# A change to a kernel

A Trainium2 kernel in raw Bass. Each change is traced through the code before it is run; then its result is given, and at the end why.

## The inputs

From the reference program:

~~~python
kernel_name = 'mk_perceiver_d2_seqx_r4_96bbb4'
~~~

The reference program's inputs, by name, type and shape:

~~~text
x: float32 [8, 64, 256]
ctx_768: float32 [8, 1601, 192]
L0_xattn_Wq: float32 [256, 512]
L0_xattn_Wk: float32 [192, 512]
L0_xattn_Wv: float32 [192, 512]
L0_xattn_Wout: float32 [512, 256]
L0_xattn_bout: float32 [256]
L0_attn_P_Q: float32 [256, 256]
L0_attn_P_K: float32 [256, 256]
L0_attn_P_V: float32 [256, 256]
L0_attn_P_O: float32 [256, 256]
L0_ffn_w1: float32 [256, 1024]
L0_ffn_b1: float32 [1024]
L0_ffn_w2: float32 [1024, 256]
L0_ffn_b2: float32 [256]
L1_xattn_Wq: float32 [256, 1024]
L1_xattn_Wk: float32 [192, 1024]
L1_xattn_Wv: float32 [192, 1024]
L1_xattn_Wo: float32 [1024, 256]
L1_xattn_bo: float32 [256]
L1_attn_w_qkv: float32 [768, 256]
L1_attn_b_qkv: float32 [768]
L1_attn_ln_gamma: float32 [256]
L1_attn_ln_beta: float32 [256]
L1_ffn_gate_w: float32 [256, 64]
L1_ffn_shared_gate_w: float32 [256, 1]
L1_ffn_shared_gate_up_w: float32 [256, 1024]
L1_ffn_shared_down_w: float32 [512, 256]
L1_ffn_expert_gate_up_w: float32 [64, 256, 256]
L1_ffn_expert_down_w: float32 [64, 128, 256]
~~~

## The kernel

This version passes the check below. Parts that the changes do not touch are left out, as marked.

~~~python
from contextlib import ExitStack
import numpy as np
import concourse.bass as bass
from concourse import mybir
F32 = mybir.dt.float32
F16 = mybir.dt.float16
BF16 = mybir.dt.bfloat16
ALU = mybir.AluOpType
ACT = mybir.ActivationFunctionType
AXX = mybir.AxisListType.X
P = 128
B, S, D = 8, 64, 256
T = B * S
NT = T // P
NK = 1601
CD = 192
C0, C1 = 128, 64
KT = (NK + P - 1) // P
KL = NK - (KT - 1) * P
NH = 16
DK = D // NH
FF = 1024
E, IE, ISH = 64, 128, 512
TOPK, CAPACITY = 8, 128
EPS = 1e-5
ROUND = 1.5 * 2.0 ** 23
PHASES = 6
def rope_tables():
    freq = np.float32(10000.0) ** (-np.arange(0, DK, 2, dtype=np.float32) / np.float32(DK))
    ang = np.arange(S, dtype=np.float32)[:, None] * freq.astype(np.float32)[None, :]
    cos, sin = np.cos(ang).astype(np.float32), np.sin(ang).astype(np.float32)
    c = np.zeros((DK, S), np.float32)
    s = np.zeros((DK, S), np.float32)
    c[0::2], c[1::2] = cos.T, cos.T
    s[0::2], s[1::2] = -sin.T, sin.T
    return np.tile(c, (P // DK, 1)), np.tile(s, (P // DK, 1))
def perceiver(nc, a, out):
    with ExitStack() as ctx:
        def sb(name, floats, dt=F32):
            return ctx.enter_context(nc.sbuf_tensor(name, [P, floats], dt))
        def sem(name):
            return ctx.enter_context(nc.semaphore(name))
        X_ = sb("X", NT * D)
        X = X_[:, :].rearrange("p (t d) -> p t d", t=NT)
        xnT_ = sb("xnT", 2 * T)
        xnT = xnT_[:, :].rearrange("p (k n) -> p k n", k=2)
        QA = sb("QA", 8 * B * P)
        QB = sb("QB", 8 * B * P)
        A = sb("A", 8 * T)
        CX = sb("CX", 2 * 3 * 1602, F16)
        CR = sb("CR", 2 * KT * 386, F16)
# ... lines 52 to 55 left out
        PT = sb("PT", 2 * KT * P, F16)
        On = sb("On", CD)
        WVO = sb("WVO", 4096)
        WQK = sb("WQK", 4096)
# ... lines 60 to 64 left out
        mask16 = sb("mask16", S, BF16)
        one16 = sb("one16", P, BF16)
        small = sb("small", 512)
        PS = ctx.enter_context(nc.psum_tensor("PS", [P, 8, 512], F32))
        XN = Pr[:, 0:NT * D].rearrange("p (t d) -> p t d", t=NT)
        stats = small[:, 0:24].rearrange("p (t s) -> p t s", t=NT)
        mv = small[:, 24:32].rearrange("p (t s) -> p t s", t=NT)
        std = small[:, 32:36]
        rstd = small[:, 36:40]
        bias_x0, bias_f, bias_x1 = (bias_rows[:, i * D:(i + 1) * D] for i in range(3))
        eps_c = small[:, 40:41]
        nmax = small[:, 42:44]
        rden = small[:, 44:45]
        b1_c = small[:, 48:56]
        gel0 = small[:, 56:57]
        gel1 = small[:, 57:58]
        s_ident = sem("s_ident")
        s_const = sem("s_const")
        s_x = sem("s_x")
        s_memset = sem("s_memset")
        vch = sem("vch")
        ach = sem("ach")
        gch = sem("gch")
        count = {"v": 0, "a": 0, "g": 0}
        def vlink(eng, ins):
            count["v"] += 1
            ins.then_inc(vch, 1)
            eng.wait_ge(vch, count["v"])
        def glink(eng, ins):
            count["g"] += 1
            ins.then_inc(gch, 1)
            eng.wait_ge(gch, count["g"])
        LN = {k: sem(f"ln_{k}") for k in ("var", "std", "xn", "T", "xnT")}
        NORMS = {n: (NT * (i + (i > 4)), NT * i) for i, n in enumerate(("l0x", "l0a", "l0f", "l1x", "l1a", "l1m"))}
        def ln_steps(rounds):
            return [[(k, n - k) for k in range(rounds + 1) if 0 <= n - k < NT] for n in range(NT + rounds)]
        def ln_variance_count(rounds):
            order = [kt for step in ln_steps(rounds) for kt in step if kt[0] < rounds]
            return {kt: n + 1 for n, kt in enumerate(order)}
        def ln_vector(v, n, finish=None, affine=None):
            z, (before, _) = LN, NORMS[n]
            rounds = 2 if affine else 1
            count_of = ln_variance_count(rounds)
            def moments(t, src):
                vlink(v, v.bn_stats(stats[:, t, :], src))
                v.bn_aggr(mv[:, t, :], stats[:, t, :]).then_inc(z["var"], 1)
            for k, t in [kt for step in ln_steps(rounds) for kt in step]:
                if k == 0:
                    if finish:
# ... lines 114 to 122 left out
                elif affine:
# ... lines 124 to 127 left out
                    v.scalar_tensor_tensor(out=XN[:, t, :], in0=XN[:, t, :], scalar=rstd[:, t:t + 1], in1=beta,
                                           op0=ALU.mult, op1=ALU.add).then_inc(z["xn"], 1)
                else:
                    v.tensor_scalar(XN[:, t, :], X[:, t, :], mv[:, t, 0:1], rstd[:, t:t + 1],
                                    ALU.subtract, ALU.mult).then_inc(z["xn"], 1)
        def ln_scalar(s, n, rounds=1):
            z, (before, tiles) = LN, NORMS[n]
            count_of = ln_variance_count(rounds)
            def store(t):
                s.wait_ge(z["T"], tiles + t + 1)
                s.copy(xnT[:, :, t * P:(t + 1) * P],
                       PS[:, 6 + t % 2, 0:2 * P].rearrange("p (k n) -> p k n", k=2)).then_inc(z["xnT"], 1)
            for m, step in enumerate(ln_steps(rounds)):
                for k, t in step:
                    if k < rounds:
                        s.wait_ge(z["var"], before + count_of[k, t])
                        s.activation(std[:, t:t + 1], mv[:, t, 1:2], ACT.Sqrt, bias=eps_c).then_inc(z["std"], 1)
                if m > rounds:
                    store(m - rounds - 1)
            store(NT - 1)
        def ln_tensor(pe, n):
            z, tiles = LN, NORMS[n][1]
            if n == "l0x":
                pe.wait_ge(s_ident, 16)
            for t in range(NT):
                pe.wait_ge(z["xn"], tiles + t + 1)
                if t >= 2:
                    pe.wait_ge(z["xnT"], tiles + t - 1)
                for k in range(2):
                    i = pe.transpose(PS[:, 6 + t % 2, k * P:(k + 1) * P], XN[:, t, k * P:(k + 1) * P], ident[:, :])
                i.then_inc(z["T"], 1)
            pe.wait_ge(z["xnT"], tiles + NT)
        class Cross:
            def __init__(self, n, heads, g0):
# ... lines 162 to 202 left out
        def raw_loads(sp, L, batches):
            for b in batches:
                g = L.g0 + b
                if g:
                    sp.wait_ge(L.prep if b else L0.prep, 3 * (b or B))
                sp.dma_start(raw0[:, 0:NK], a["ctxT"][b, 0:C0, :]).then_inc(L.raw, 16)
                sp.dma_start(raw1[0:C1, 0:NK], a["ctxT"][b, C0:CD, :]).then_inc(L.raw, 16)
                sp.dma_start(raw1[C1:P, 0:NK], a["ctxT"][b, C0:CD, :]).then_inc(L.raw, 16)
                sp.dma_start(rawR[:, 0:(KT - 1) * CD].rearrange("p (t c) -> p t c", c=CD),
                             a["ctx"][b, 0:(KT - 1) * P, :].rearrange("(t p) c -> p t c", p=P)).then_inc(L.raw, 16)
                sp.dma_start(rawR[0:KL, (KT - 1) * CD:], a["ctx"][b, (KT - 1) * P:, :]).then_inc(L.raw, 16)
        def cx_of(par):
            return CX[:, par * 3 * 1602:(par + 1) * 3 * 1602].rearrange("p (s n) -> p s n", s=3)
        def cr_of(par):
            return CR[:, par * KT * 386:(par + 1) * KT * 386].rearrange("p (t n) -> p t n", t=KT)
        def context_head(v, L, b, par, n):
# ... lines 219 to 231 left out
            i.then_inc(L.cast, 1)
        def context_rests(g_, L, batches):
            for b in batches:
                cx, cr = cx_of((L.g0 + b) % 2), cr_of((L.g0 + b) % 2)
                if b or L.g0:
                    g_.wait_ge(L.prep if b else L0.prep, 3 * (b or B))
                g_.wait_ge(L.cast, 3 * b + 1)
                g_.tensor_tensor(cx[:, 1, 0:NK], raw0[:, 0:NK], cx[:, 0, 0:NK], ALU.subtract).then_inc(L.prep, 1)
                g_.wait_ge(L.prep, 3 * b + 1)
                g_.wait_ge(L.cast, 3 * b + 2)
                g_.tensor_tensor(cx[C1:P, 2, 0:NK], raw1[C1:P, 0:NK], cx[C1:P, 2, 0:NK], ALU.subtract)\
                    .then_inc(L.prep, 1)
                g_.wait_ge(L.prep, 3 * b + 2)
                g_.wait_ge(L.cast, 3 * b + 3)
                g_.tensor_tensor(cr[:, :, CD + 1:2 * CD + 1], rawR[:, :].rearrange("p (t c) -> p t c", c=CD),
                                 cr[:, :, 0:CD], ALU.subtract).then_inc(L.prep, 1)
        def queries_tensor(pe, L):
            pe.wait_ge(L.wqk, 48)
# ... lines 250 to 266 left out
        def queries_scalar(s, L):
            for j in range(L.np):
                s.wait_ge(L.q, j + 1)
                s.activation(L.xq[:, j, :], PS[:, j % 2, :], ACT.Copy, scale=0.125).then_inc(L.qT, 1)
            for h in range(L.heads):
                for c, q6 in ((0, L.qa6), (1, L.qb6)):
                    s.wait_ge(L.w, 2 * h + c + 1)
                    s.copy(q6[:, :, h // 2, 0, h % 2, :],
                           PS[:, 2 + 2 * (h % 2) + c, :].rearrange("p (b q) -> p b q", b=B)).then_inc(L.wA, 1)
        def queries_vector(v, L):
            for h in range(L.heads):
                for c, q6 in ((0, L.qa6), (1, L.qb6)):
                    v.wait_ge(L.wA, 2 * h + c + 1)
                    v.tensor_tensor(q6[:, :, h // 2, 1, h % 2, :],
                                    PS[:, 2 + 2 * (h % 2) + c, :].rearrange("p (b q) -> p b q", b=B),
                                    q6[:, :, h // 2, 0, h % 2, :], ALU.subtract).then_inc(L.wV, 1)
        CH = [(0, 512), (512, 512), (1024, 512), (1536, NK - 1536)]
        PSf = PS[:, :, :].rearrange("p b n -> p (b n)")
        scores_ps = PSf[:, 0:NK]
        pv_ps = PS[:, 7, 0:2 * CD + 1]
        HGR = [(0, 4, 4, 0), (4, 8, 5, 0), (8, 12, 6, 0), (12, 13, 4, 256)]
        PASSES = 5
# ... lines 289 to 303 left out
        def transposes(pe, L, u, parity, k):
            pr = Pr[:, parity * 1602:parity * 1602 + NK]
            lo, hi, bank, col = HGR[k]
            for t in range(lo, hi):
                w = min(P, NK - t * P)
                i = pe.transpose(PS[0:w, bank, col + (t - lo) * P:col + (t - lo + 1) * P],
                                 pr[:, t * P:t * P + w], ident[:, :])
            i.then_inc(L.tr, 1)
        def turn_result(pe, L, u):
            pe.wait_ge(L.on, u + 1)
            pe.transpose(PS[:, 4, 0:P], On[:, 0:C0], ident[:, :])
            pe.transpose(PS[0:C1, 4, P:2 * P], On[:, C0:CD], ident[:, :]).then_inc(L.otr, 1)
        pt = PT[:, :].rearrange("p (s t q) -> p s t q", s=2, t=KT)
        def attend(pe, L, u, par, k):
            cr = cr_of(par)
            lo, hi, _, _ = HGR[k]
            pe.wait_ge(L.rest, 4 * u + k + 1)
            for t in range(lo, hi):
                w = min(P, NK - t * P)
                pe.matmul(pv_ps, pt[0:w, 0, t, :], cr[0:w, t, 0:2 * CD + 1], start=(t == 0), stop=False)
                i = pe.matmul(pv_ps[:, 0:CD + 1], pt[0:w, 1, t, :], cr[0:w, t, 0:CD + 1],
                              start=False, stop=(t == KT - 1))
            if k == 3:
                i.then_inc(L.pv, 1)
        def turn_most(pe, L, u, parity, prev):
            if prev:
                pe.wait_ge(L.rest, 4 * u)
                pe.wait_ge(L.oT, u - 1)
            pe.wait_ge(L.exp, 2 * u + 1)
            transposes(pe, L, u, parity, 0)
            transposes(pe, L, u, parity, 1)
            pe.wait_ge(L.exp, 2 * u + 2)
            transposes(pe, L, u, parity, 2)
        def turn_last(pe, L, u, parity, prev):
            pe.wait_ge(L.rest, 4 * u + 1)
            if prev:
                turn_result(pe, L, u - 1)
            transposes(pe, L, u, parity, 3)
        def unit_scalar_exp(s, L, u, parity):
            s.wait_ge(L.nmax, u + 1)
            if not isinstance(u, int) or u > 1:
                s.wait_ge(L.tr, 4 * (u - 1))
            for lo, hi in ((0, 1024), (1024, NK)):
                s.activation(Pr[:, parity * 1602 + lo:parity * 1602 + hi], PSf[:, lo:hi], ACT.Exp,
                             bias=nmax[:, parity:parity + 1]).then_inc(L.exp, 1)
        def unit_scalar_heads(s, L, u):
            if not isinstance(u, int) or u > 0:
                s.wait_ge(L.pv, u)
            for k, (lo, hi, bank, col) in enumerate(HGR):
                s.wait_ge(L.tr, 4 * u + k + 1)
                w = P if k < 3 else KL
                s.copy(pt[0:w, 0, lo:hi, :], PS[0:w, bank, col:col + (hi - lo) * P].rearrange("p (t q) -> p t q", q=P))\
                    .then_inc(L.head, 1)
        def unit_vector_max(v, L, u, parity):
            v.wait_ge(L.scores, u + 1)
            v.tensor_reduce(nmax[:, parity:parity + 1], scores_ps, AXX, ALU.max, negate=True).then_inc(L.nmax, 1)
        def unit_vector_rests(v, L, u):
            for k, (lo, hi, bank, col) in enumerate(HGR):
                v.wait_ge(L.head, 4 * u + k + 1)
                w = P if k < 3 else KL
                v.tensor_tensor(pt[0:w, 1, lo:hi, :], PS[0:w, bank, col:col + (hi - lo) * P].rearrange("p (t q) -> p t q", q=P),
                                pt[0:w, 0, lo:hi, :], ALU.subtract).then_inc(L.rest, 1)
        def store_result(v, L, u):
            v.wait_ge(L.otr, u + 1)
            v.tensor_copy(L.oa[:, u, :], PS[:, 4, 0:P])
            v.tensor_copy(L.ob[:, u, :], PS[0:C1, 4, P:2 * P]).then_inc(L.oT, 1)
        def normalise(v, L, u):
            v.wait_ge(L.pv, u + 1)
            v.reciprocal(rden, pv_ps[:, CD:CD + 1]).then_inc(L.yx, 1)
            if not isinstance(u, int) or u > 0:
                v.wait_ge(L.otr, u)
            v.wait_ge(L.yx, 2 * u + 1)
            v.tensor_scalar(On[:, :], pv_ps[:, CD + 1:], rden, None, ALU.mult).then_inc(L.yx, 1)
            v.wait_ge(L.yx, 2 * u + 2)
            v.scalar_tensor_tensor(out=On[:, :], in0=pv_ps[:, 0:CD], scalar=rden, in1=On[:, :],
                                   op0=ALU.mult, op1=ALU.add).then_inc(L.on, 1)
        PAIRS = B // 2
        def over_batch_pairs(eng, first, body):
            with eng.Fori(first, PAIRS - 1) as i:
                body(i * 2, False)
            body(B - 2, True)
# ... lines 385 to 409 left out
        def units_scalar(s, L):
            n = L.np
            unit_scalar_exp(s, L, 0, 0)
            def pair(b, last):
                for s_ in range(2 * n):
                    u = b * n + s_
                    unit_scalar_heads(s, L, u)
                    if s_ < 2 * n - 1 or not last:
                        unit_scalar_exp(s, L, u + 1, (s_ + 1) % 2)
            pair(0, False)
            over_batch_pairs(s, 1, pair)
# ... lines 421 to 458 left out
        def project_scalar(s, L):
            for j in range(L.np):
                s.wait_ge(L.av, j + 1)
                s.copy(L.xq[:, j, :], PS[:, j % 2, :]).then_inc(L.ao, 1)
        def project_vector(v, L):
            v.wait_ge(L.bias, 16)
            row_ = bias_x1 if L.g0 else bias_x0
            for t in range(NT):
                i = v.tensor_tensor(X[:, t, :], X[:, t, :], row_, ALU.add)
            vlink(v, i)
        def project_finish(L):
            def finish(v, t):
                v.wait_ge(L.y, t + 1)
                return v.tensor_tensor(X[:, t, :], PS[:, 2 + t, 0:D], X[:, t, :], ALU.add)
            return finish
# ... lines 474 to 477 left out
        def cross_loads_qk(sp, L, w):
            sp.dma_start(L.wq, w["wq"].rearrange("(k p) n -> p k n", p=P)).then_inc(L.wqk, 16)
            wk = w["wkT"].rearrange("(j p) c -> p j c", p=P)
            sp.dma_start(L.wk[:, :, 0:CD], wk).then_inc(L.wqk, 16)
            sp.dma_start(L.wk[:, :, CD:256], wk[:, :, C0:CD]).then_inc(L.wqk, 16)
        def cross_loads_vo(sp, L, w):
            sp.dma_start(L.wv[:, 0, :], w["wv"][0:C0, :]).then_inc(L.wvo, 16)
            sp.dma_start(L.wv[0:C1, 1, :], w["wv"][C0:CD, :]).then_inc(L.wvo, 16)
            sp.dma_start(L.wo, w["wo"].rearrange("(j p) n -> p j n", p=P)).then_inc(L.wvo, 16)
        QT = A[:, 0:2 * T].rearrange("p (f n) -> p f n", f=2)
        KB = A[:, 2 * T:6 * T].rearrange("p (f e n) -> p f e n", f=2, e=2)
        OT = A[:, 6 * T:8 * T].rearrange("p (f n) -> p f n", f=2)
# ... lines 490 to 495 left out
        NG = 8
# ... lines 497 to 518 left out
        WA = QA[:, 4096:4096 + 6 * 512].rearrange("p (w k n) -> p w k n", w=6, k=2)
        WB = WQK[:, 0:6 * D].rearrange("p (k w n) -> p w k n", k=2, w=3)
        SA = Self("l0a", True, WA)
        SB = Self("l1a", False, WB)
# ... lines 523 to 525 left out
        def block_of(n):
            return blk[:, (n + 2) % 6, :]
# ... lines 528 to 551 left out
            def attend_of(n):
                f, g = n // 4, n % 4
                pe.wait_ge(L.te, n + 1)
                if n == 0:
                    pe.wait_ge(L.ve, 8)
                for b in range(B):
                    i = pe.matmul(PS[32 * g:32 * g + 32, 6 + f, b * S:(b + 1) * S],
                                  Vb[:, b, f * P + 32 * g:f * P + 32 * g + 32],
                                  PTs[:, g, b // 2, (b % 2) * S:(b % 2 + 1) * S], start=True, stop=True)
                i.then_inc(L.o, 1)
# ... lines 562 to 602 left out
        def self_scalar(s, L):
            for f in range(2):
# ... lines 605 to 609 left out
                else:
                    s.wait_ge(L.p, 2 * f + 1)
                    s.wait_ge(L.wl, 32)
                    s.activation(QT[:, f, :], PS[:, 4 + 2 * f, :], ACT.Identity, bias=b_c[:, f:f + 1]).then_inc(L.qt, 1)
            def exponentials(n):
                s.wait_ge(L.m, n + 1)
                s.activation(block_of(n), block_of(n), ACT.Exp, scale=0.25).then_inc(L.ex, 1)
            def store_turned(n):
                s.wait_ge(L.t, n + 1)
                if n >= 4:
                    s.wait_ge(L.o, n - 3)
                s.copy(PTs[:, n % 4, :, :], PS[:, 4 + n % 2, :].rearrange("p (t q) -> p t q", t=NT)).then_inc(L.te, 1)
            def store_output(f):
                s.wait_ge(L.o, 4 * f + 4)
                if L.rope:
                    s.copy(OT[:, f, :], PS[:, 6 + f, :]).then_inc(L.oe, 1)
                else:
                    s.activation(OT[:, f, :], PS[:, 6 + f, :], ACT.Identity, bias=b_c[:, 4 + f:5 + f]).then_inc(L.oe, 1)
            for n in range(4):
                exponentials(n)
# ... lines 630 to 647 left out
        def by_batch(ap):
            return ap.rearrange("p (b q) -> p b q", b=B)
        def over(ap, shape, axis):
            return ap.unsqueeze(axis).to_broadcast(shape)
        PARTS = ((0, 1), (2, 3), (4, 5), (0, 1))
        def self_vector(v, L):
            if L.rope:
# ... lines 655 to 657 left out
                for n in range(4):
                    if n == 3:
                        v.wait_ge(L.sum, 1)
                    for i, table in enumerate((cosT, sinT)):
                        v.wait_ge(L.p, 2 * n + i + 1)
                        v.tensor_tensor(by_batch(blk[:, PARTS[n][i], :]), by_batch(PS[:, 2 * n + i, :]),
                                        over(table[:, :], [P, B, S], 1), ALU.mult).then_inc(L.pe, 1)
            else:
                v.wait_ge(L.wl, 32)
# ... lines 667 to 669 left out
                for f in range(2):
                    v.wait_ge(L.p, 2 * f + 2)
                    for e in range(2):
                        v.tensor_scalar(KB[:, f, e, :], PS[:, 5 + 2 * f, :], eo[:, e:e + 1], b_eo[:, e, f:f + 1],
                                        ALU.mult, ALU.add).then_inc(L.kb, 1)
            def less_maxima(n):
                sc = PS[:, n % 4, :].rearrange("p (h k) -> p h k", k=S)
                v.wait_ge(L.s, n + 1)
                vlink(v, v.tensor_reduce(smx[:, n % 4, :], sc, AXX, ALU.max))
                if L.rope and n == 2:
                    v.wait_ge(L.sum, 3)
                if n >= 6:
                    v.wait_ge(L.t, n - 5)
                v.tensor_tensor(block_of(n).rearrange("p (h k) -> p h k", k=S), sc,
                                over(smx[:, n % 4, :], [P, 8, S], 2), ALU.subtract).then_inc(L.m, 1)
            def sums(n):
                v.wait_ge(L.ex, n + 1)
                if n >= 4:
                    v.wait_ge(L.pn, n - 3)
                vlink(v, v.tensor_reduce(ssm[:, n % 4, :], block_of(n).rearrange("p (h k) -> p h k", k=S), AXX, ALU.add))
                v.reciprocal(ssm[:, n % 4, :], ssm[:, n % 4, :]).then_inc(L.rs, 1)
            for n in range(NG + 1):
                if n < NG:
                    less_maxima(n)
                if n:
                    sums(n - 1)
        def self_gpsimd(g, L, cross):
            g.wait_ge(cross.av, cross.np)
            g.memset(Vb_, 0.0).then_inc(L.vz, 1)
            if L.rope:
                for n in range(4):
                    g.wait_ge(L.pe, 2 * n + 2)
                    one, two = (blk[:, i, :] for i in PARTS[n])
                    i = g.tensor_tensor(one if n % 2 else QT[:, n // 2, :], one, two, ALU.add)
                    i.then_inc(L.sum, 1)
            for n in range(NG):
                g.wait_ge(L.rs, n + 1)
                p3 = block_of(n).rearrange("p (h k) -> p h k", k=S)
                g.tensor_tensor(p3, p3, over(ssm[:, n % 4, :], [P, 8, S], 2), ALU.mult).then_inc(L.pn, 1)
        def self_finish(L):
            def finish(v, t):
                v.wait_ge(L.y, t + 1)
                return v.tensor_tensor(X[:, t, :], PS[:, t, 0:D], X[:, t, :], ALU.add)
            return finish
        W1 = QB[:, 4096:6144].rearrange("p (k n) -> p k n", k=2)
        W2 = QB[:, 6144:8192].rearrange("p (f n) -> p f n", f=8)
        NF = FF // P
        fb = QA[:, 0:8 * T].rearrange("p (i n) -> p i n", i=8)
        for k in ("f_w", "f_bias", "f_b1", "f_h", "f_a", "f_v", "f_g", "f_n", "f_u", "f_o"):
            LN[k] = sem(k)
        STEP = ROUND * 64
        def ffn_tensor(pe):
            pe.wait_ge(LN["f_w"], 48)
            def up(f):
                if f >= 2:
                    pe.wait_ge(LN["f_a"], f - 1)
                for k in range(2):
                    i = pe.matmul(PS[:, f % 2, :], W1[:, k, f * P:(f + 1) * P], xnT[:, k, :],
                                  start=(k == 0), stop=(k == 1))
                i.then_inc(LN["f_h"], 1)
            up(0)
            for f in range(NF):
                if f + 1 < NF:
                    up(f + 1)
                pe.wait_ge(LN["f_n"], f + 1)
                for t in range(NT):
                    i = pe.matmul(PS[:, 2 + t, 0:D], fb[:, 6 + f % 2, t * P:(t + 1) * P], W2[:, f, :],
                                  start=(f == 0), stop=(f == NF - 1))
                i.then_inc(LN["f_u"], 1)
        def ffn_scalar(s):
            s.wait_ge(LN["f_b1"], 1)
            for f in range(NF):
                s.wait_ge(LN["f_h"], f + 1)
                if f >= 1:
                    s.wait_ge(LN["f_n"], f)
                s.activation(fb[:, 0, :], PS[:, f % 2, :], ACT.Identity, bias=b1_c[:, f:f + 1], scale=256.0)\
                    .then_inc(LN["f_a"], 1)
                s.wait_ge(LN["f_v"], f + 1)
                s.activation(fb[:, 3, :], fb[:, 2, :], ACT.Gelu, bias=gel0, scale=2.0 ** -8)
                s.activation(fb[:, 4, :], fb[:, 2, :], ACT.Gelu, bias=gel1, scale=2.0 ** -8).then_inc(LN["f_g"], 1)
        def ffn_vector(v):
            v.wait_ge(LN["f_w"], 48)
            v.tensor_scalar(b1_c, b1_c, 256.0, None, ALU.mult).then_inc(LN["f_b1"], 1)
            v.wait_ge(LN["f_bias"], 16)
            vlink(v, v.tensor_scalar(bias_f, bias_f, 256.0, None, ALU.mult))
            for f in range(NF):
                v.wait_ge(LN["f_a"], f + 1)
                vlink(v, v.tensor_scalar(fb[:, 0, :], fb[:, 0, :], ROUND, ROUND, ALU.add, ALU.subtract))
                vlink(v, v.tensor_scalar(fb[:, 1, :], fb[:, 0, :], -1024.0, 1024.0, ALU.max, ALU.min))
                v.tensor_scalar(fb[:, 2, :], fb[:, 1, :], -31.5, STEP, ALU.add, ALU.add).then_inc(LN["f_v"], 1)
                v.wait_ge(LN["f_v"], f + 1)
                vlink(v, v.scalar_tensor_tensor(out=fb[:, 1, :], in0=fb[:, 2, :], scalar=STEP, in1=fb[:, 1, :],
                                                op0=ALU.subtract, op1=ALU.subtract))
                v.wait_ge(LN["f_g"], f + 1)
                vlink(v, v.tensor_tensor(fb[:, 4, :], fb[:, 3, :], fb[:, 4, :], ALU.subtract))
                vlink(v, v.scalar_tensor_tensor(out=fb[:, 4, :], in0=fb[:, 4, :], scalar=4.0, in1=fb[:, 1, :],
                                                op0=ALU.mult, op1=ALU.mult))
                vlink(v, v.scalar_tensor_tensor(out=fb[:, 4, :], in0=fb[:, 3, :], scalar=256.0, in1=fb[:, 4, :],
                                                op0=ALU.mult, op1=ALU.add))
                vlink(v, v.tensor_scalar(fb[:, 4, :], fb[:, 4, :], ROUND, ROUND + 1024.0, ALU.add, ALU.subtract))
                if f >= 2:
                    v.wait_ge(LN["f_u"], f - 1)
                v.scalar_tensor_tensor(out=fb[:, 6 + f % 2, :], in0=fb[:, 0, :], scalar=1024.0, in1=fb[:, 4, :],
                                       op0=ALU.max, op1=ALU.add).then_inc(LN["f_n"], 1)
        def ffn_finish(v, t):
            v.wait_ge(LN["f_u"], NF)
            z = fb[:, 0, 0:D]
            vlink(v, v.tensor_tensor(z, PS[:, 2 + t, 0:D], bias_f, ALU.add))
            vlink(v, v.tensor_scalar(z, z, ROUND, ROUND, ALU.add, ALU.subtract))
            return v.scalar_tensor_tensor(out=X[:, t, :], in0=z, scalar=1.0 / 256, in1=X[:, t, :],
                                          op0=ALU.mult, op1=ALU.add)
        NS = 8
        slot = QA[:, 0:NS * 768].rearrange("p (s w) -> p s w", s=NS)
        wsh = WQK[:, 1536:3584].rearrange("p (k n) -> p k n", k=2)
        wdn = rawR[:, 0:4 * D].rearrange("p (c n) -> p c n", c=4)
        wrt = rawR[:, 1024:1024 + 2 * 65].rearrange("p (k n) -> p k n", k=2)
        tri = rawR[:, 1280:1280 + 2 * P].rearrange("p (i n) -> p i n", i=2)
        hsh = QB[:, 1024:1024 + 4 * T].rearrange("p (c n) -> p c n", c=4)
        sg = QB[:, 3072:3072 + 2 * T].rearrange("p (i n) -> p i n", i=2)
        wthl = QB[:, 4096:4096 + NT * E].bitcast(F16).rearrange("p (t e s) -> p t e s", t=NT, s=2)
        posm = QB[:, 4352:4352 + NT * E].rearrange("p (t e) -> p t e", t=NT)
        xh = PT[:, 0:NT * D].rearrange("p (t d) -> p t d", t=NT)
        xl = PT[:, NT * D:2 * NT * D].rearrange("p (t d) -> p t d", t=NT)
        iota = rawR[:, 1536:1600].bitcast(F16)
        id16 = rawR[:, 1600:1664].bitcast(F16)
        hf = rawR[:, 1664:1920].rearrange("p (i n) -> p i n", i=2)
        oh = raw0[:, 0:512].bitcast(F16).rearrange("p (i t n) -> p i t n", i=2, t=NT)
        oht = raw0[:, 512:1536].bitcast(F16).rearrange("p (i n) -> p i n", i=4)
        xg = raw1[:, 0:512].bitcast(F16).rearrange("p (i s k n) -> p i s k n", i=2, s=2, k=2)
        sl = raw1[:, 512:768].rearrange("p (i n) -> p i n", i=2)
        hh = raw1[:, 768:1024].bitcast(F16).rearrange("p (i s n) -> p i s n", i=2, s=2)
# ... lines 801 to 857 left out
        def router_scalar(s):
            s.wait_ge(LN["m_rm"], 1)
            for t in range(NT):
                i = s.activation(lg[:, t, :], PS[:, 0, t * P:t * P + E], ACT.Exp, bias=rm[:, t:t + 1])
            i.then_inc(LN["m_re"], 1)
            s.activation(sgm, PS[:, 0, :].rearrange("p (t e) -> p t e", t=NT)[:, :, E], ACT.Sigmoid)\
                .then_inc(LN["m_re"], 1)
            for c in range(4):
                s.wait_ge(LN["m_sh"], c + 1)
                if c >= 2:
                    s.wait_ge(LN["m_hs"], c - 1)
                s.activation(sg[:, c % 2, :], PS[:, 2, :], ACT.Silu).then_inc(LN["m_sg"], 1)
        def router_vector(v):
            v.wait_ge(LN["m_r"], 1)
            lp = PS[:, 0, :].rearrange("p (t e) -> p t e", t=NT)[:, :, 0:E]
            v.tensor_reduce(rm, lp, AXX, ALU.max, negate=True).then_inc(LN["m_rm"], 1)
            v.tensor_copy(xh, XN).then_inc(LN["m_xh"], 1)
            for c in range(4):
                v.wait_ge(LN["m_sg"], c + 1)
                v.tensor_tensor(hsh[:, c, :], PS[:, 3, :], sg[:, c % 2, :], ALU.mult).then_inc(LN["m_hs"], 1)
            v.wait_ge(LN["m_re"], 1)
            vlink(v, v.tensor_reduce(rs, lg, AXX, ALU.add))
# ... lines 880 to 886 left out
            vlink(v, i)
            v.tensor_scalar(sel, sel, 0.0, None, ALU.is_lt).then_inc(LN["m_sel"], 1)
            vlink(v, v.tensor_reduce(rs, top, AXX, ALU.add))
            vlink(v, v.reciprocal(rs, rs))
# ... lines 891 to 897 left out
            vlink(v, v.scalar_tensor_tensor(out=posm, in0=pos, scalar=1.0, in1=sel, op0=ALU.add, op1=ALU.mult))
            v.tensor_scalar(posm, posm, -1.0, None, ALU.add).then_inc(LN["m_wt"], 1)
            vlink(v, v.tensor_tensor(wt, wt, sel, ALU.mult))
            vlink(v, v.tensor_copy(wthl[:, :, :, 0], wt))
            v.tensor_tensor(wthl[:, :, :, 1], wt, wthl[:, :, :, 0], ALU.subtract).then_inc(LN["m_wt"], 1)
            v.wait_ge(LN["m_re"], 2)
            for t in range(NT):
                v.wait_ge(LN["m_ys"], t + 1)
                v.scalar_tensor_tensor(out=X[:, t, :], in0=PS[:, 4 + t, 0:D], scalar=sgm[:, t:t + 1], in1=X[:, t, :],
                                       op0=ALU.mult, op1=ALU.add).then_inc(LN["m_yd"], 1)
        def after(eng, sm, n):
            if not isinstance(n, int) or n > 0:
                eng.wait_ge(sm, n)
# ... lines 911 to 928 left out
        def expert_gate_up(pe, e, n):
            w = wh[:, n % 4, :, 0:512].rearrange("p s (k f) -> p s k f", k=2)
            after(pe, e_xg, e + 1)
            after(pe, e_split, e + 1)
            after(pe, e_hf, e - 1)
            for h in range(2):
                for n_, (a_, b_, k) in enumerate([(a_, b_, k) for a_, b_ in ((0, 0), (0, 1), (1, 0)) for k in range(2)]):
                    i = pe.matmul(PS[:, 2 + n % 2, h * P:(h + 1) * P], w[:, a_, k, h * P:(h + 1) * P],
                                  xg[:, n % 2, b_, k, :], start=(n_ == 0), stop=(n_ == 5))
            i.then_inc(e_gu, 1)
        def expert_down(pe, e, n):
            after(pe, e_hl, e + 1)
            after(pe, e_ol, e)
            for n_, (a_, b_) in enumerate(((0, 0), (0, 1), (1, 0))):
                i = pe.matmul(PS[:, 5, 0:D], hh[:, n % 2, a_, :], wh[:, n % 4, b_, 512:768],
                              start=(n_ == 0), stop=(n_ == 2))
            i.then_inc(e_out, 1)
        def expert_combine(pe, e, n):
            after(pe, e_ol, e + 1)
            for t in range(NT):
                for m in range(2):
                    i = pe.matmul(PS[:, 6 + t // 2, (t % 2) * D:(t % 2 + 1) * D], oht[:, n % 4, t * P:(t + 1) * P],
                                  oo[:, n % 2, m, :], start=(isinstance(e, int) and e == 0 and t % 2 == 0 and m == 0),
                                  stop=(isinstance(e, int) and e == E - 1), skip_group_check=True)
            i.then_inc(e_comb, 1)
        def experts(eng, step):
            for e in range(-3, NS):
                step(e, e % NS)
            with eng.Fori(1, E // NS - 1) as c:
                for n in range(NS):
                    step(c * NS + n, n)
            for n in range(NS):
                step(E - NS + n, n)
        def is_expert(e):
            return not isinstance(e, int) or 0 <= e < E
# ... lines 964 to 967 left out
            def step(e, n):
                if is_expert(e + 1):
                    expert_gate_up(pe, e + 1, (n + 1) % NS)
                if is_expert(e):
                    expert_down(pe, e, n)
                if is_expert(e + 2):
                    expert_turn_and_gather(pe, e + 2, (n + 2) % NS)
                if is_expert(e - 1):
                    expert_combine(pe, e - 1, (n - 1) % NS)
            experts(pe, step)
            expert_combine(pe, E - 1, NS - 1)
        def experts_scalar(s):
            s.wait_ge(LN["m_xl"], 1)
            def step(e, n):
# ... lines 982 to 991 left out
                if is_expert(e + 3):
                    k = (n + 3) % NS
                    c = (e + 3 - k) // NS if isinstance(e, int) else None
                    s.wait_ge(e_w[k], 32 * (c + 1) if c is not None else (e + (3 - k + NS)) * (32 // NS))
                    after(s, e_out, e)
                    s.copy(wh[:, (n + 3) % 4, 0, :], slot[:, k, :]).then_inc(e_cast, 1)
# ... lines 998 to 1002 left out
        def experts_vector(v):
            def step(e, n):
                if is_expert(e + 1):
                    m = (n + 1) % 2
                    after(v, e_silu, e + 2)
                    after(v, e_hl, e)
                    v.tensor_tensor(hf[:, m, :], PS[:, 2 + m, P:2 * P], sl[:, m, :], ALU.mult).then_inc(e_hf, 1)
                    after(v, e_out, e)
                    after(v, e_hf, e + 2)
                    v.tensor_copy(hh[:, m, 0, :], hf[:, m, :]).then_inc(e_hh, 1)
                    after(v, e_hh, e + 2)
                    v.tensor_tensor(hh[:, m, 1, :], hf[:, m, :], hh[:, m, 0, :], ALU.subtract).then_inc(e_hl, 1)
                if is_expert(e):
                    after(v, e_ohi, e + 1)
                    v.scalar_tensor_tensor(out=oo[:, n % 2, 1, :], in0=PS[:, 5, 0:D], scalar=wsl[:, n % 4:n % 4 + 1],
                                           in1=oo[:, n % 2, 0, :], op0=ALU.mult, op1=ALU.subtract).then_inc(e_ol, 1)
                if is_expert(e + 2):
                    k = (n + 2) % 4
# ... lines 1021 to 1036 left out
        def experts_gpsimd(g):
            g.wait_ge(LN["m_xh"], 1)
            g.tensor_tensor(xl, XN, xh, ALU.subtract).then_inc(LN["m_xl"], 1)
            g.wait_ge(LN["m_xl"], 1)
            def step(e, n):
                if is_expert(e + 3):
                    after(g, e_cast, e + 4)
                    after(g, e_split, e + 3)
                    g.tensor_tensor(wh[:, (n + 3) % 4, 1, :], slot[:, (n + 3) % NS, :], wh[:, (n + 3) % 4, 0, :],
                                    ALU.subtract).then_inc(e_split, 1)
            experts(g, step)
        def experts_sync(sp):
            def load(e, n):
                after(sp, e_split, e - NS + 1)
                gu = a["L1_ffn_expert_gate_up_w"]
                dn = a["L1_ffn_expert_down_w"]
                ge = gu[bass.ds(e, 1)] if not isinstance(e, int) else gu[e:e + 1]
                de = dn[bass.ds(e, 1)] if not isinstance(e, int) else dn[e:e + 1]
                sp.dma_start(slot[:, n, 0:512].rearrange("p (k f) -> p k f", k=2),
                             ge.rearrange("o (k p) f -> p (o k) f", p=P)).then_inc(e_w[n], 16)
                sp.dma_start(slot[:, n, 512:768], de.rearrange("o p f -> p (o f)")).then_inc(e_w[n], 16)
# ... lines 1058 to 1067 left out
        def row(ap):
            return ap.rearrange("(o n) -> o n", o=1).to_broadcast([P, D])
        @block.sync
        def _(sp):
# ... lines 1072 to 1082 left out
            cross_loads_vo(sp, L0, w0)
            sp.dma_start(bias_x0, row(a["L0_xattn_bout"])).then_inc(L0.bias, 16)
            sp.dma_start(bias_f, row(a["L0_ffn_b2"])).then_inc(LN["f_bias"], 16)
            sp.dma_start(bias_x1, row(a["L1_xattn_bo"])).then_inc(L1.bias, 16)
            for n, k in enumerate(("PQT", "PQsT", "PKT", "PKsT", "PVT", "POT")):
                sp.dma_start(WA[:, n, :, :], a["L0_attn_" + k].rearrange("(k p) n -> p k n", p=P)).then_inc(SA.wl, 16)
            sp.dma_start(W1, a["L0_ffn_w1"].rearrange("(k p) n -> p k n", p=P)).then_inc(LN["f_w"], 16)
            sp.dma_start(W2, a["L0_ffn_w2"].rearrange("(f p) n -> p f n", p=P)).then_inc(LN["f_w"], 16)
            sp.dma_start(b1_c, a["L0_ffn_b1_cols"]).then_inc(LN["f_w"], 16)
            sp.dma_start(b_c, a["L1_attn_b_cols"]).then_inc(SB.wl, 16)
            if PHASES > 3:
# ... lines 1094 to 1109 left out
                    sp.dma_start(wdn, a["L1_ffn_shared_down_w"].rearrange("(c p) n -> p c n", p=P)).then_inc(LN["m_w"], 16)
                    sp.dma_start(wrt, a["L1_ffn_gates"].rearrange("(k p) n -> p k n", p=P)).then_inc(LN["m_w"], 16)
                    sp.dma_start(iota, a["iota16"]).then_inc(LN["m_w"], 16)
                    sp.dma_start(id16, a["id16"]).then_inc(LN["m_w"], 16)
                    sp.dma_start(tri, a["tri"].rearrange("p (i n) -> p i n", i=2)).then_inc(LN["m_w"], 16)
                sp.wait_ge(L1.pv, B * L1.np)
                sp.wait_ge(L1.rest, 4 * B * L1.np)
                sp.dma_start(gam, row(a["L1_attn_ln_gamma"])).then_inc(s_gb, 16)
                sp.dma_start(bet, row(a["L1_attn_ln_beta"])).then_inc(s_gb, 16)
            if PHASES > 5:
                sp.wait_ge(L1.av, L1.np)
                experts_sync(sp)
            sp.wait_ge(x_done, NT)
            sp.dma_start(out.rearrange("(t p) d -> p t d", p=P), X).then_inc(s_out, 16)
            sp.wait_ge(s_out, 16)
        @block.gpsimd
        def _(g):
            g.memset(CR[:, :].rearrange("p (t n) -> p t n", n=386)[:, :, CD:CD + 1], 1.0).then_inc(s_memset, 1)
            g.memset(rawR[:, (KT - 1) * CD:], 0.0).then_inc(s_memset, 1)
            context_rests(g, L0, range(B))
            if PHASES > 3:
                context_rests(g, L1, [0])
            if PHASES > 1:
                self_gpsimd(g, SA, L0)
            if PHASES > 3:
                context_rests(g, L1, range(1, B))
            if PHASES > 4:
                self_gpsimd(g, SB, L1)
            if PHASES > 5:
                experts_gpsimd(g)
        @block.scalar
        def _(s):
            s.wait_ge(s_memset, 5)
            for n in range(PHASES):
                ln_scalar(s, ("l0x", "l0a", "l0f", "l1x", "l1a", "l1m")[n], 2 if n == 4 else 1)
                if n in (0, 3):
                    L = (L0, L1)[n // 3]
                    queries_scalar(s, L)
                    units_scalar(s, L)
                    project_scalar(s, L)
                elif n in (1, 4):
                    self_scalar(s, (SA, SB)[n // 3])
                elif n == 2:
                    ffn_scalar(s)
                else:
                    router_scalar(s)
                    experts_scalar(s)
        @block.vector
        def _(v):
            v.memset(eps_c, EPS).then_inc(s_memset, 1)
            v.memset(gel0, -STEP / 256).then_inc(s_memset, 1)
            v.memset(gel1, -STEP / 256 + 0.25).then_inc(s_memset, 1)
            v.wait_ge(s_x, 16)
            finish = None
            for n in range(PHASES):
                ln_vector(v, ("l0x", "l0a", "l0f", "l1x", "l1a", "l1m")[n], finish, (gam, bet, s_gb) if n == 4 else None)
                if n in (0, 3):
                    L = (L0, L1)[n // 3]
# ... lines 1168 to 1187 left out
        def _(pe):
            for n in range(PHASES):
                ln_tensor(pe, ("l0x", "l0a", "l0f", "l1x", "l1a", "l1m")[n])
                if n in (0, 3):
                    L = (L0, L1)[n // 3]
# ... lines 1193 to 1202 left out
def kernel(**inputs):
# ... lines 1204 to 1237 left out
    a = {k: nc.dram_tensor(k + "_dram", v.shape, mybir.dt.from_np(v.dtype), kind="ExternalInput").ap() for k, v in arrays.items()}
    out = nc.dram_tensor("out_dram", (T, D), F32, kind="ExternalOutput").ap()
# ... lines 1240 to 1243 left out
~~~

## The check

Each version is built for the chip and then run in the instruction-level simulator with its race detector on. The run must end, and the outputs must be finite and agree with the reference within bounds. A version can fail by a data race, a semaphore race, a deadlock, NaN or inf, wrong values, a read of memory that it has not written, or a refusal by the build. The simulator fills memory that was never written with NaN and refuses most reads of bytes that still belong to an earlier tile. The race detector takes semaphore waits and drains, with what follows from them, as order. Queue order serves between TensorE's matmuls and transposes, except in the row-tile case below; on another engine it does not order a compute instruction's write after an earlier compute instruction's read, whatever the distance. It also counts as data races, when nothing orders them, two engines on one PSUM bank and 32-partition quadrant, reads included; two matmuls from different row tiles of one tiling mode into one bank and quadrant; and two Pool instructions in which different Q7 cores both read or both write the same 16 partitions, the cores being counted from each operand's start partition. A wait on an engine's compute instruction covers its earlier compute instructions. Most reads of SBUF or PSUM bytes last written under another tensor's name are refused, padding included.

## Change 1, to the kernel above

~~~diff
--- before.py
+++ after.py
@@ -86,6 +86,10 @@
         ach = sem("ach")
         gch = sem("gch")
         count = {"v": 0, "a": 0, "g": 0}
+        def vmark(ins):
+            count["v"] += 1
+            ins.then_inc(vch, 1)
+            return count["v"]
         def vlink(eng, ins):
             count["v"] += 1
             ins.then_inc(vch, 1)
@@ -714,66 +718,99 @@
         W1 = QB[:, 4096:6144].rearrange("p (k n) -> p k n", k=2)
         W2 = QB[:, 6144:8192].rearrange("p (f n) -> p f n", f=8)
         NF = FF // P
-        fb = QA[:, 0:8 * T].rearrange("p (i n) -> p i n", i=8)
-        for k in ("f_w", "f_bias", "f_b1", "f_h", "f_a", "f_v", "f_g", "f_n", "f_u", "f_o"):
+        fbuf = QA[:, 0:16 * T].rearrange("p (i n) -> p i n", i=16)
+        F_C, F_B, F_G0, F_D, F_Y, F_O, F_N = range(7)
+        def fb(f, i):
+            return fbuf[:, 12 + f % 4 if i == F_N else 2 * i + f % 2, :]
+        for k in ("f_w", "f_bias", "f_b1", "f_h", "f_a", "f_v", "f_g", "f_d", "f_y", "f_x", "f_n", "f_u", "f_o"):
             LN[k] = sem(k)
         STEP = ROUND * 64
         def ffn_tensor(pe):
             pe.wait_ge(LN["f_w"], 48)
             def up(f):
-                if f >= 2:
-                    pe.wait_ge(LN["f_a"], f - 1)
+                if f >= 4:
+                    pe.wait_ge(LN["f_a"], f - 3)
                 for k in range(2):
-                    i = pe.matmul(PS[:, f % 2, :], W1[:, k, f * P:(f + 1) * P], xnT[:, k, :],
+                    i = pe.matmul(PS[:, (0, 1, 6, 7)[f % 4], :], W1[:, k, f * P:(f + 1) * P], xnT[:, k, :],
                                   start=(k == 0), stop=(k == 1))
                 i.then_inc(LN["f_h"], 1)
-            up(0)
+            for f in range(NF + 2):
+                if f < NF:
+                    up(f)
+                if f >= 2:
+                    c = f - 2
+                    pe.wait_ge(LN["f_n"], c + 1)
+                    for t in range(NT):
+                        i = pe.matmul(PS[:, 2 + t, 0:D], fb(c, F_O)[:, t * P:(t + 1) * P], W2[:, c, :],
+                                      start=(c == 0), stop=(c == NF - 1))
+                    i.then_inc(LN["f_u"], 1)
+        def ffn_scalar(s):
+            s.wait_ge(LN["f_b1"], 1)
+            def hidden(f):
+                s.wait_ge(LN["f_h"], f + 1)
+                if f >= 4:
+                    s.wait_ge(LN["f_n"], f - 3)
+                s.activation(fb(f, F_N), PS[:, (0, 1, 6, 7)[f % 4], :], ACT.Identity, bias=b1_c[:, f:f + 1], scale=256.0)\
+                    .then_inc(LN["f_a"], 1)
+            hidden(0)
             for f in range(NF):
                 if f + 1 < NF:
-                    up(f + 1)
-                pe.wait_ge(LN["f_n"], f + 1)
-                for t in range(NT):
-                    i = pe.matmul(PS[:, 2 + t, 0:D], fb[:, 6 + f % 2, t * P:(t + 1) * P], W2[:, f, :],
-                                  start=(f == 0), stop=(f == NF - 1))
-                i.then_inc(LN["f_u"], 1)
-        def ffn_scalar(s):
-            s.wait_ge(LN["f_b1"], 1)
-            for f in range(NF):
-                s.wait_ge(LN["f_h"], f + 1)
-                if f >= 1:
-                    s.wait_ge(LN["f_n"], f)
-                s.activation(fb[:, 0, :], PS[:, f % 2, :], ACT.Identity, bias=b1_c[:, f:f + 1], scale=256.0)\
-                    .then_inc(LN["f_a"], 1)
+                    hidden(f + 1)
                 s.wait_ge(LN["f_v"], f + 1)
-                s.activation(fb[:, 3, :], fb[:, 2, :], ACT.Gelu, bias=gel0, scale=2.0 ** -8)
-                s.activation(fb[:, 4, :], fb[:, 2, :], ACT.Gelu, bias=gel1, scale=2.0 ** -8).then_inc(LN["f_g"], 1)
+                s.activation(fb(f, F_G0), fb(f, F_B), ACT.Gelu, bias=gel0, scale=2.0 ** -8)
+                s.activation(fb(f, F_D), fb(f, F_B), ACT.Gelu, bias=gel1, scale=2.0 ** -8).then_inc(LN["f_g"], 1)
         def ffn_vector(v):
             v.wait_ge(LN["f_w"], 48)
             v.tensor_scalar(b1_c, b1_c, 256.0, None, ALU.mult).then_inc(LN["f_b1"], 1)
             v.wait_ge(LN["f_bias"], 16)
             vlink(v, v.tensor_scalar(bias_f, bias_f, 256.0, None, ALU.mult))
-            for f in range(NF):
-                v.wait_ge(LN["f_a"], f + 1)
-                vlink(v, v.tensor_scalar(fb[:, 0, :], fb[:, 0, :], ROUND, ROUND, ALU.add, ALU.subtract))
-                vlink(v, v.tensor_scalar(fb[:, 1, :], fb[:, 0, :], -1024.0, 1024.0, ALU.max, ALU.min))
-                v.tensor_scalar(fb[:, 2, :], fb[:, 1, :], -31.5, STEP, ALU.add, ALU.add).then_inc(LN["f_v"], 1)
-                v.wait_ge(LN["f_v"], f + 1)
-                vlink(v, v.scalar_tensor_tensor(out=fb[:, 1, :], in0=fb[:, 2, :], scalar=STEP, in1=fb[:, 1, :],
-                                                op0=ALU.subtract, op1=ALU.subtract))
-                v.wait_ge(LN["f_g"], f + 1)
-                vlink(v, v.tensor_tensor(fb[:, 4, :], fb[:, 3, :], fb[:, 4, :], ALU.subtract))
-                vlink(v, v.scalar_tensor_tensor(out=fb[:, 4, :], in0=fb[:, 4, :], scalar=4.0, in1=fb[:, 1, :],
-                                                op0=ALU.mult, op1=ALU.mult))
-                vlink(v, v.scalar_tensor_tensor(out=fb[:, 4, :], in0=fb[:, 3, :], scalar=256.0, in1=fb[:, 4, :],
-                                                op0=ALU.mult, op1=ALU.add))
-                vlink(v, v.tensor_scalar(fb[:, 4, :], fb[:, 4, :], ROUND, ROUND + 1024.0, ALU.add, ALU.subtract))
-                if f >= 2:
-                    v.wait_ge(LN["f_u"], f - 1)
-                v.scalar_tensor_tensor(out=fb[:, 6 + f % 2, :], in0=fb[:, 0, :], scalar=1024.0, in1=fb[:, 4, :],
-                                       op0=ALU.max, op1=ALU.add).then_inc(LN["f_n"], 1)
+            for f in range(NF + 1):
+                g = f - 1
+                if f < NF:
+                    v.wait_ge(LN["f_a"], f + 1)
+                    rounded = vmark(v.tensor_scalar(fb(f, F_N), fb(f, F_N), ROUND, ROUND, ALU.add, ALU.subtract))
+                if g >= 0:
+                    v.wait_ge(LN["f_d"], g + 1)
+                    product = vmark(v.scalar_tensor_tensor(out=fb(g, F_D), in0=fb(g, F_D), scalar=4.0,
+                                                           in1=fb(g, F_C), op0=ALU.mult, op1=ALU.mult))
+                if f < NF:
+                    v.wait_ge(vch, rounded)
+                    clamped = vmark(v.tensor_scalar(fb(f, F_C), fb(f, F_N), -1024.0, 1024.0, ALU.max, ALU.min))
+                if g >= 0:
+                    v.wait_ge(vch, product)
+                    if g >= 2:
+                        v.wait_ge(LN["f_n"], g - 1)
+                    total = vmark(v.scalar_tensor_tensor(out=fb(g, F_Y), in0=fb(g, F_G0), scalar=256.0,
+                                                         in1=fb(g, F_D), op0=ALU.mult, op1=ALU.add))
+                if f < NF:
+                    v.wait_ge(vch, clamped)
+                    v.tensor_scalar(fb(f, F_B), fb(f, F_C), -31.5, STEP, ALU.add, ALU.add).then_inc(LN["f_v"], 1)
+                if g >= 0:
+                    v.wait_ge(vch, total)
+                    v.tensor_scalar(fb(g, F_Y), fb(g, F_Y), ROUND, ROUND + 1024.0, ALU.add, ALU.subtract)\
+                        .then_inc(LN["f_y"], 1)
+                if f < NF:
+                    v.wait_ge(LN["f_v"], f + 1)
+                    vmark(v.scalar_tensor_tensor(out=fb(f, F_C), in0=fb(f, F_B), scalar=STEP, in1=fb(f, F_C),
+                                                 op0=ALU.subtract, op1=ALU.subtract))
+                    way = count["v"]
+                    v.wait_ge(vch, way)
+        def ffn_gpsimd(g_):
+            for f in range(NF + 1):
+                if f < NF:
+                    g_.wait_ge(LN["f_g"], f + 1)
+                    g_.tensor_tensor(fb(f, F_D), fb(f, F_G0), fb(f, F_D), ALU.subtract).then_inc(LN["f_d"], 1)
+                if f:
+                    c = f - 1
+                    g_.wait_ge(LN["f_y"], c + 1)
+                    if c >= 2:
+                        g_.wait_ge(LN["f_u"], c - 1)
+                    g_.tensor_scalar(fb(c, F_O), fb(c, F_N), 1024.0, None, ALU.max).then_inc(LN["f_x"], 1)
+                    g_.wait_ge(LN["f_x"], c + 1)
+                    g_.tensor_tensor(fb(c, F_O), fb(c, F_O), fb(c, F_Y), ALU.add).then_inc(LN["f_n"], 1)
         def ffn_finish(v, t):
             v.wait_ge(LN["f_u"], NF)
-            z = fb[:, 0, 0:D]
+            z = fb(0, t)[:, 0:D]
             vlink(v, v.tensor_tensor(z, PS[:, 2 + t, 0:D], bias_f, ALU.add))
             vlink(v, v.tensor_scalar(z, z, ROUND, ROUND, ALU.add, ALU.subtract))
             return v.scalar_tensor_tensor(out=X[:, t, :], in0=z, scalar=1.0 / 256, in1=X[:, t, :],
@@ -1131,6 +1168,8 @@
                 context_rests(g, L1, [0])
             if PHASES > 1:
                 self_gpsimd(g, SA, L0)
+            if PHASES > 2:
+                ffn_gpsimd(g)
             if PHASES > 3:
                 context_rests(g, L1, range(1, B))
             if PHASES > 4:
~~~

### Trace

1. Hunks in order.
 - `vmark` is new: it increments `vch` and the count without waiting.
 - `fb` was eight 512-float rows of QA. `fbuf` is now 16 rows, QA[:, 0:8192]: C 0-1, B 2-3, G0 4-5, D 6-7, Y 8-9, O 10-11, N 12-15. There are three new semaphores, `f_d`, `f_y` and `f_x`.
 - `ffn_tensor` puts hidden chunks in banks 0, 1, 6, 7 and runs the down matmuls two chunks late, still in banks 2-5.
 - `ffn_scalar` issues `hidden(f + 1)` before Gelu f.
 - `ffn_vector` interleaves chunk f with chunk g = f-1.
 - `ffn_gpsimd` is new: the Gelu difference, the max and the final add.
 - `ffn_finish` takes scratch `fb(0, t)`.
 - The Pool block calls `ffn_gpsimd(g)` after `self_gpsimd(g, SA, L0)`.

2. Does fbuf fit? `QA = sb("QA", 8 * B * P)` is 8*8*128 = 8192 floats, and 16*T = 8192, an exact fit. In `12 + f % 4 if i == F_N else 2 * i + f % 2` the conditional covers the whole sum, so N gives 12..15 and O gives at most 11. No rows overlap.

3. Do rows 8-13 destroy WA (QA 4096:7168) too early? WA feeds layer 0's self-attention on TensorE. The first write into rows 8-15 is `hidden(0)` to row 12, after `f_h >= 1`. That increment sits on a matmul behind all self-attention matmuls in TensorE's queue; the Trainium skill's TensorE page states that matmuls complete in program order. The Y and O writes come later in the same chain. What the omitted SP lines load during this phase, and where the omitted self-attention views lie, is not visible and is not guessed at.

4. Banks 6 and 7 held the LN transposes. `ln_tensor` ends with `pe.wait_ge(z["xnT"], tiles + NT)`, so ScalarE has finished reading both before `up(2)` writes bank 6. The next LN's transposes need `xn`, after the finish has waited `f_u >= 8`, which follows all `f_n` and hence all `f_a`. For reuse, `up(4)` into bank 0 waits `f_a >= 1`, and `up(7)` into bank 7 waits `f_a >= 4`, which is hidden(3). Banks 2-5 are written by TensorE alone until `f_u >= 8`; bank 0 in `up(0)` comes after the previous finish, through `xn` and `xnT`. No two engines share a bank unordered.

5. Row N. hidden(4) writes row 12 after `f_n >= 1`. The readers of chunk 0 were VectorE's round and clamp (before `f_v`, so before `f_y`) and Pool's max, which Pool waits for through `f_x` before the add that raises `f_n`. hidden(7) waits for 4. VectorE's in-place round waits `f_a >= f + 1`, and its clamp waits `vch >= rounded`.

6. Rows G0 and D. Gelu f waits `f_v >= f + 1`. Take f = 2, rows 4 and 6: readers of chunk 0 are Pool's subtract and VectorE's product and total, all in vector trip 1 or before it. VectorE's trip-2 B instruction, which raises `f_v` to 3, follows them and its wait covers them. Pool's subtract 0 is covered because VectorE waited `f_d >= 1`. In chunk g itself, `f_g` sits on the second Gelu, covering both results; product waits `f_d`, and total waits `vch >= product`.

7. Rows B and C. B(2) overwrites row 2, read by Gelu 0 and by the first C correction. Trip 1 waited `f_d >= 1`, whose Pool instruction waited `f_g >= 1`; the correction was waited through `way`. Clamp(2) overwrites row 0: product(0) in trip 1 was waited by `v.wait_ge(vch, product)`. product(g) reads the corrected C of the previous trip after `v.wait_ge(vch, way)`. B reads C after `clamped`; the correction reads B after `f_v`.

8. Row Y. total(2) writes row 8 in trip 3 after `f_n >= 1`, so Pool's add of chunk 0 has finished reading it. The round of Y waits `total`. Pool reads Y and N after `f_y`, raised by that round. On the last trip f = 8, g = 7 only product, total and round run; `f_n >= 6` covers chunk 5.

9. Row O. Pool's max(2) writes row 10 after `f_u >= 1`, so down(0) has read it; max(7) waits `f_u >= 6`, chunk 5. The add waits `f_x`. Both instructions start at partition 0 and each core keeps its own partitions.

10. Can several outstanding `vch` increments meet a wait out of order? In trip f >= 1, rounded = k, product = k+1, clamped = k+2, total = k+3, correction = k+4. All come from VectorE, whose queue is strict FIFO, and each threshold names one instruction in that sequence. The waits at k, k+1 and so on each cover the earlier instructions. `f_v` and `f_y` are raised only by VectorE, `f_d`, `f_x` and `f_n` only by Pool. A following `vlink` in the finish counts on from the same total, with no increment missing.

11. Does the ring deadlock? Follow the starts: up(0), up(1), up(2); PE then needs `f_n >= 1`. Scalar does hidden(0), hidden(1), then Gelu 0 after `f_v = 1`. Pool subtracts 0 and waits `f_g >= 2`. Vector trip 1 has `f_a = 2` and `f_d = 1`, and raises `f_v` to 2 and `f_y` to 1. Scalar does hidden(2), available from up(2), then Gelu 1; Pool subtracts 1, then combines 0, giving `f_n = 1`. PE does down(0) and up(3).
 In a middle trip, hidden(5) needs `f_n >= 2`, that is Pool's trip 2, needing Gelu 2, already behind; PE before down(3) has issued up(5). At the end down(6) needs `f_n = 7`, from Pool trip 7 after Gelu 7; down(7) needs trip 8, which waits only `f_y >= 8` and `f_u >= 6`. All are reachable.

12. Pool order outside the phase: `context_rests(g, L1, [0])` already stood before `self_gpsimd(g, SA, L0)`, so it cannot depend on the FFN. The later `context_rests(g, L1, range(1, B))` follows the FFN, and the FFN needs none of it.

13. Values. Old: max(c0, 1024) plus the rounded Y. New: the max of N and 1024 on Pool, then plus Y. N holds the rounded, unclamped value, as the old `fb[:, 0, :]` did. Difference, factor 4, C correction, 256 and ROUND constants keep their order. All Pool operands are fp32 in SBUF, none in PSUM, and the elementwise path computes in fp32.

14. Finish: `fb(0, t)` gives rows 0, 2, 4, 6 for t = 0..3, distinct scratch. Their last users (Gelu 6, Pool 6, vector) precede `f_u >= 8`. The two `vlink` calls order each z chain.

15. Weighing: no fault was found in the printed lines. The riskiest new access is Scalar's Gelu f overwriting G0 and D with two rows only, closed by `s.wait_ge(LN["f_v"], f + 1)` standing after total(f-2) in VectorE's order. Residual risk is unseen use of QA's upper half and the semaphore total. The forecast is that the version passes.

Verdict before the run: it passes the check (chance of passing: 88 in 100).

### Result

The version passed the check.

## Why change 1 passed

A near version deadlocked:

~~~text
DeadlockException: Deadlock detected!
simulate(): machine quiescent with 57 timeline(s) still parked — deadlock:
  core 0 I-1269: parked on SemWait { wait: SyncWait { sync_type: semaphore, id: 213, ant_name: Some("f_n"), wait_mode: sem_ge_imm, wait_value: Some(1), wait_reg: None }, receive_overhead_ns: 8 }
  core 0 I-146: parked on SemWait { wait: SyncWait { sync_type: semaphore, id: 161, ant_name: Some("l1x_prep"), wait_mode: sem_ge_imm, wait_value: Some(6), wait_reg: None }, receive_overhead_ns: 0 }
[cut]
~~~

From that version to this one:

~~~diff
--- before.py
+++ after.py
@@ -719,8 +719,8 @@
         W2 = QB[:, 6144:8192].rearrange("p (f n) -> p f n", f=8)
         NF = FF // P
-        fbuf = QA[:, 0:16 * T].rearrange("p (q i n) -> p q i n", q=2, i=8)
-        F_N, F_C, F_B, F_G0, F_G1, F_D, F_Y, F_O = range(8)
+        fbuf = QA[:, 0:16 * T].rearrange("p (i n) -> p i n", i=16)
+        F_C, F_B, F_G0, F_D, F_Y, F_O, F_N = range(7)
         def fb(f, i):
-            return fbuf[:, f % 2, i, :]
+            return fbuf[:, 12 + f % 4 if i == F_N else 2 * i + f % 2, :]
         for k in ("f_w", "f_bias", "f_b1", "f_h", "f_a", "f_v", "f_g", "f_d", "f_y", "f_x", "f_n", "f_u", "f_o"):
             LN[k] = sem(k)
@@ -749,6 +749,6 @@
             def hidden(f):
                 s.wait_ge(LN["f_h"], f + 1)
-                if f >= 2:
-                    s.wait_ge(LN["f_n"], f - 1)
+                if f >= 4:
+                    s.wait_ge(LN["f_n"], f - 3)
                 s.activation(fb(f, F_N), PS[:, (0, 1, 6, 7)[f % 4], :], ACT.Identity, bias=b1_c[:, f:f + 1], scale=256.0)\
                     .then_inc(LN["f_a"], 1)
@@ -759,5 +759,5 @@
                 s.wait_ge(LN["f_v"], f + 1)
                 s.activation(fb(f, F_G0), fb(f, F_B), ACT.Gelu, bias=gel0, scale=2.0 ** -8)
-                s.activation(fb(f, F_G1), fb(f, F_B), ACT.Gelu, bias=gel1, scale=2.0 ** -8).then_inc(LN["f_g"], 1)
+                s.activation(fb(f, F_D), fb(f, F_B), ACT.Gelu, bias=gel1, scale=2.0 ** -8).then_inc(LN["f_g"], 1)
         def ffn_vector(v):
             v.wait_ge(LN["f_w"], 48)
@@ -779,4 +779,6 @@
                 if g >= 0:
                     v.wait_ge(vch, product)
+                    if g >= 2:
+                        v.wait_ge(LN["f_n"], g - 1)
                     total = vmark(v.scalar_tensor_tensor(out=fb(g, F_Y), in0=fb(g, F_G0), scalar=256.0,
                                                          in1=fb(g, F_D), op0=ALU.mult, op1=ALU.add))
@@ -798,5 +800,5 @@
                 if f < NF:
                     g_.wait_ge(LN["f_g"], f + 1)
-                    g_.tensor_tensor(fb(f, F_D), fb(f, F_G0), fb(f, F_G1), ALU.subtract).then_inc(LN["f_d"], 1)
+                    g_.tensor_tensor(fb(f, F_D), fb(f, F_G0), fb(f, F_D), ALU.subtract).then_inc(LN["f_d"], 1)
                 if f:
                     c = f - 1
~~~

The easiest break is a wait cycle between ScalarE and Pool. ScalarE issues `hidden(f + 1)` before Gelu f, and Pool subtracts chunk f, after `g_.wait_ge(LN["f_g"], f + 1)`, before it combines chunk f-1 and raises `f_n`.

The near version kept F_N in two rows (`f % 2`) and made `hidden(f)` wait for `f_n >= f - 1`. So hidden(2) waited for `f_n >= 1`. Pool's combine of chunk 0 stands behind `f_g >= 2`, which Gelu 1 raises, and Gelu 1 stands behind hidden(2) in ScalarE's queue. That is a cycle.

The message shows a wait for `f_n` at 1. ScalarE's hidden(2) and TensorE's down(0) both have that wait, so which one is I-1269 is not named. The park on `l1x_prep` at 6 is likely SP, starved because Pool never reaches `context_rests(g, L1, range(1, B))`.

Now F_N has rows 12 to 15 and the wait is `s.wait_ge(LN["f_n"], f - 3)` from f = 4. hidden(4) needs chunk 0 combined, which needs nothing of ScalarE's after Gelu 1, already issued. The old wait also kept Y's two rows safe; `v.wait_ge(LN["f_n"], g - 1)` before `total` takes over that duty. The rule comes from the code: a wait must not need an increment that follows it in its own queue. ScalarE's strict FIFO is stated by the Trainium skill.

On a chip. No chip run of this version is shown, and a pass in the simulator leaves that open.

The trace in hindsight. The forecast was right, and step 11 decided it by walking the queues; steps 5 and 8 close the reuse of N and Y.

Step 11 is false in "trip 8, which waits only `f_y >= 8` and `f_u >= 6`": it also waits `f_x >= 8`, met by Pool's own preceding max.

Step 10 is false in "In trip f >= 1 ... correction = k+4": that holds for f = 1 to 7. Trip 8 has two `vch` increments, product and total.

Step 3 left the omitted self-attention views and loads open. The pass settles under this checker that nothing there collides with the wider `fbuf`, and that the semaphores fit.

Step 15 names G0 and D as riskiest; the near run points to hidden's `f_n` wait instead.

To carry over. When a stage is issued ahead of another on one in-order queue, check that its buffer-reuse wait needs no increment that depends on work queued behind it. When more buffers loosen that wait, find which other rows it had protected and what orders them now.
